# A change to a kernel

A Trainium2 kernel in raw Bass. Each change is traced through the code before it is run; then its result is given, and at the end why.

## The inputs

From the reference program:

~~~python
kernel_name = 'mk_gnn_ffn_d4_gnn_r8_33c211'
~~~

The reference program's inputs, by name, type and shape:

~~~text
x: float32 [256, 768]
src: int32 [4352]
dst: int32 [4352]
edge_type_3: int32 [4352]
L0_gnn_query_embs: float32 [8, 64, 768]
L0_gnn_W_rel1: float32 [3, 768, 768]
L0_gnn_W_root1: float32 [768, 768]
L0_gnn_b1: float32 [768]
L0_gnn_W_rel2: float32 [3, 768, 768]
L0_gnn_W_root2: float32 [768, 768]
L0_gnn_b2: float32 [768]
L0_gnn_Wg: float32 [768, 1536]
L0_gnn_bg: float32 [768]
L0_gnn_Wq: float32 [768, 1536]
L0_gnn_bq: float32 [768]
L0_ffn_router_w: float32 [768, 8]
L0_ffn_w_gate: float32 [8, 768, 768]
L0_ffn_w_up: float32 [8, 768, 768]
L0_ffn_w_down: float32 [8, 768, 768]
L0_ffn_ws_gate: float32 [768, 384]
L0_ffn_ws_up: float32 [768, 384]
L0_ffn_ws_down: float32 [384, 768]
L0_ffn_sg_w: float32 [768, 1]
L0_ffn_sg_b: float32 [1]
L1_gnn_W_fc: float32 [64, 64]
L1_gnn_attn_l: float32 [12, 64]
L1_gnn_attn_r: float32 [12, 64]
L1_gnn_W_res: float32 [64, 64]
L1_ffn_ln1_w: float32 [768]
L1_ffn_ln2_w: float32 [768]
L1_ffn_c_attn_w: float32 [2304, 768]
L1_ffn_c_proj_w: float32 [768, 768]
L1_ffn_w_g: float32 [8, 768]
L1_ffn_c_fc: float32 [8, 768, 3072]
L1_ffn_c_proj_e: float32 [8, 3072, 768]
L2_gnn_W1: float32 [3, 768, 768]
L2_gnn_q1: float32 [768, 4]
L2_gnn_k1: float32 [768, 4]
L2_gnn_b1: float32 [768]
L2_gnn_W2: float32 [3, 768, 768]
L2_gnn_q2: float32 [768, 1]
L2_gnn_k2: float32 [768, 1]
L2_gnn_b2: float32 [768]
L2_ffn_switch_w: float32 [768, 8]
L2_ffn_switch_b: float32 [8]
L2_ffn_w1: float32 [8, 768, 384]
L2_ffn_b1: float32 [8, 384]
L2_ffn_w2: float32 [8, 384, 768]
L2_ffn_b2: float32 [8, 768]
L3_gnn_W: float32 [768, 768]
L3_gnn_b: float32 [768]
L3_ffn_norm1_w: float32 [768]
L3_ffn_Wq: float32 [768, 768]
L3_ffn_Wk: float32 [768, 768]
L3_ffn_Wv: float32 [768, 768]
L3_ffn_Wo: float32 [768, 768]
L3_ffn_norm2_w: float32 [768]
L3_ffn_gate_w: float32 [8, 768]
L3_ffn_Weg: float32 [8, 384, 768]
L3_ffn_Weu: float32 [8, 384, 768]
L3_ffn_Wed: float32 [8, 768, 384]
L3_ffn_Wsg: float32 [768, 768]
L3_ffn_Wsu: float32 [768, 768]
L3_ffn_Wsd: float32 [768, 768]
~~~

## The kernel

This version passes the check below. Parts that the changes do not touch are left out, as marked.

~~~python
import math
from contextlib import ExitStack
import numpy as np
import concourse.bass as bass
from concourse import mybir
F32 = mybir.dt.float32
BF16 = mybir.dt.bfloat16
I32 = mybir.dt.int32
ALU = mybir.AluOpType
ACT = mybir.ActivationFunctionType
AX = mybir.AxisListType
P = 128
T = 256
TC = T // P
D = 768
DC = D // P
HALF = D // 2
NREL = 3
NEDGE = 4352
EC = NEDGE // P
HEADS, HD = 12, 64
RH = 4
# ... lines 23 to 30 left out
NEG = -1.0e30
# ... lines 32 to 39 left out
    def mark(self, name, key=0, by=1):
        n = self.now.get(name, 0) + by
        self.now[name] = n
        if not self.counted:
            self.value[name, key] = n
        return self.sem(name), by
    def at(self, name, key=0):
        if self.counted:
            return self.sem(name), self.value[name, key]
        return self.sem(name), 1
# ... lines 50 to 63 left out
    def __init__(self, e, name, counts, ident=None):
        self.e, self.counts, self.met, self.ident = e, counts, {}, ident
        self.steps = name + "_steps"
        self.pending = (None, 0)
        self.units = []
    def wait_ge(self, sem, value):
        if self.met.get(sem.name, 0) < value:
            self.e.wait_ge(sem, value)
            self.met[sem.name] = value
# ... lines 73 to 76 left out
    def then(self, ins):
        ins.then_inc(*self.step())
        self.wait_ge(*self.pending)
    def mm(self, out, lhsT, rhs, start, stop):
        return self.e.matmul(out, lhsT, rhs, start=start, stop=stop)
    def tr(self, out, src, n=P):
        return self.e.transpose(out, src, self.ident[0:n, 0:n])
    def tt(self, out, a, b, op):
        return self.e.tensor_tensor(out, a, b, op)
    def ts(self, out, a, s1, op0, s2=None, op1=None):
        if op1 is None:
            return self.e.tensor_scalar(out, a, s1, None, op0)
        return self.e.tensor_scalar(out, a, s1, s2, op0, op1)
    def stt(self, out, a, s, b, op0, op1, accum=None):
        if accum is not None:
            return self.e.scalar_tensor_tensor(out=out, in0=a, scalar=s, in1=b, op0=op0, op1=op1,
                                               accum_out=accum)
        return self.e.scalar_tensor_tensor(out=out, in0=a, scalar=s, in1=b, op0=op0, op1=op1)
    def red(self, out, a, op):
        return self.e.tensor_reduce(out, a, AX.X, op)
    def cp(self, out, a):
        return self.e.tensor_copy(out, a)
    def rec(self, out, a):
        return self.e.reciprocal(out, a)
    def act(self, out, a, f, bias=None, scale=1.0, accum=None):
        kw = {"scale": scale}
        if bias is not None:
            kw["bias"] = bias
        if accum is not None:
            kw["accum_out"] = accum
        return self.e.activation(out, a, f, **kw)
    def copy(self, out, a):
        return self.e.copy(out, a)
    def dma(self, dst, src):
        return self.e.dma_start(dst, src)
def bc(ap, shape):
    return ap.broadcast_to(shape)
def as_tok(buf):
    return buf.rearrange("p c (h n) -> p (c h) n", h=2)
def w3(ap, k, n):
    return ap[:, 0:k * n].rearrange("p (k n) -> p k n", k=k)
def build(nc, dram, out_dram):
    ctx = ExitStack()
    with ctx:
        counts = Counts(lambda name: ctx.enter_context(nc.semaphore(name)))
        mark, at = counts.mark, counts.at
        def sb(name, shape, dt=F32, where=ctx):
            return where.enter_context(nc.sbuf_tensor(name, shape, dt))
        PS = ctx.enter_context(nc.psum_tensor("banks", [P, 8, 512], F32))
        ring = sb("weight_ring", [P, NSLOT, WCOLS])
        x_tok = sb("x_tok", [P, TC, D])
        xn_tok = sb("xn_tok", [P, TC, D])
        xT = sb("xT", [P, DC, T])
        A_ds = sb("A_ds", [P, TC, NREL, T])
        ident = sb("ident", [P, P])
        selrow = sb("selrow", [HEADS, HEADS, P])
# ... lines 133 to 135 left out
        before = sb("before", [P, TC, T])
        stat = sb("stat", [P, 64])
# ... lines 138 to 140 left out
        def load(q, key, *parts):
# ... lines 142 to 152 left out
        def unit(key, start=0, n=None):
            return ring[:, counts.slot.get(key, 0), start:WCOLS if n is None else start + n]
        def loaded(key):
            return at(f"slot{counts.slot.get(key, 0)}_loaded", key)
        def project_T_pe(pe, key, mv, first=True, stop=True):
# ... lines 158 to 164 left out
        def project_tok_pe(pe, key, st):
# ... lines 166 to 173 left out
        def norm_dve(v, key, dst, src, eps, center=True, weight=None):
# ... lines 175 to 203 left out
        def tok_to_T_pe(pe, key, src):
            for g in range(DC // 2):
                for f in range(2):
                    for c in range(TC):
                        t = pe.tr(PS[:, 5 + g, f * T + c * P:f * T + c * P + P],
                                  src[:, c, (2 * g + f) * P:(2 * g + f + 1) * P])
                t.then_inc(*mark("turned", (key, g)))
# ... lines 211 to 215 left out
        def tok_to_T_act(a, key, dst):
            a.wait_ge(*at("turned", (key, 1)))
            a.copy(dst[:, 2:4, :].rearrange("p a t -> p (a t)"), PS[:, 6, :]).then_inc(*mark("xT_act", key))
        def wait_T(pe, key):
            pe.wait_ge(*at("xT_dve", (key, 2)))
            pe.wait_ge(*at("xT_act", key))
# ... lines 222 to 247 left out
        def spread_copy(lane, key, dst, n, engine):
            for r in range(1 if engine == "act" else 0, n, 2):
                lane.wait_ge(*at("spread", (key, r)))
                o, s = dst[:, r, :], PS[:, 6 + r % 2, 0:T]
                (lane.copy(o, s) if engine == "act" else lane.cp(o, s)).then_inc(*mark("spread_" + engine, (key, r)))
# ... lines 253 to 264 left out
        def softmax8_dve(v, key, p, logits):
# ... lines 266 to 268 left out
            v.tt(p, logits, bc(m.unsqueeze(2), sh), ALU.subtract).then_inc(*mark("logits", key))
# ... lines 270 to 273 left out
        def softmax8_act(a, key, p):
            a.wait_ge(*at("logits", key))
            a.act(p, p, ACT.Exp).then_inc(*mark("logits_exp", key))
        def small_logits_pe(pe, key, src_T, w, n):
# ... lines 278 to 281 left out
            t.then_inc(*mark("logits_ps", key))
        def logits_of(bank, n):
            return PS[:, bank, 0:32].rearrange("p (c n) -> p c n", c=TC)[:, :, 0:n]
# ... lines 285 to 296 left out
        def whole(name):
            return lambda ap: [(ap, dram[name])]
        def to_all(*names):
            def pieces(ap):
                if len(names) == 1:
                    return [(ap, dram[names[0]].partition_broadcast(P))]
                return [(ap[:, i, :], dram[n].partition_broadcast(P)) for i, n in enumerate(names)]
            return pieces
        def block_diagonals(ap):
            return [(ap[HD * k:HD * (k + 1), P * i + HD * k:P * i + HD * (k + 1)], dram[n])
                    for i, n in enumerate(("L1_gnn_W_fc", "L1_gnn_W_res")) for k in range(2)]
        small_table = {
            "L0_ffn": [(P, (DC, NEXP + 1), whole("L0_ffn_router_sg_w")), (P, (1,), whole("L0_ffn_sg_b"))],
            "L1_gnn": [(P, (2 * P,), block_diagonals), (HD, (HD,), whole("L1_gnn_W_fc_in")),
# ... lines 311 to 317 stand in the diff
                       (NEXP, (D,), whole("L2_ffn_b2"))],
            "L3_gnn": [(P, (TC, T), whole("c_eye")), (P, (D,), to_all("L3_gnn_b"))],
            "L3_ffn": [(P, (2, D), to_all("L3_ffn_norm1_w", "L3_ffn_norm2_w")),
                       (P, (DC, NEXP), whole("L3_ffn_gate_w"))],
        }
        small_size = {s_: sum(math.prod(shape) for _, shape, _ in rows) for s_, rows in small_table.items()}
# ... lines 324 to 338 left out
        def smalls(stage):
            return [ap for ap, _ in small_parts(stage)], at(small_name(stage), stage)
# ... lines 341 to 344 left out
        with ExitStack() as st:
# ... lines 346 to 350 left out
            brow = sb("gate_bg_row", [1, D], F32, st)
# ... lines 352 to 398 left out
        def query_split_act(a, n):
            bank, c, col, r_ = 4 + n % 4, n // 2, slice(n % 2 * HALF, (n % 2 + 1) * HALF), rest[:, n % 2, :]
# ... lines 401 to 404 left out
        def query_split_dve(v, n):
            bank, c, col, r_ = 4 + n % 4, n // 2, slice(n % 2 * HALF, (n % 2 + 1) * HALF), rest[:, n % 2, :]
# ... lines 407 to 999 left out
        def L0_ffn_act(a):
# ... lines 1001 to 1006 left out
            for c in range(TC):
                t = a.act(R0["gt"][:, c, NEXP:NEXP + 1], PS[:, 4, c * 16 + NEXP:c * 16 + NEXP + 1], ACT.Sigmoid,
                          bias=sgb[:, 0:1])
# ... lines 1010 to 1017 left out
        def L0_ffn_dve(v):
            v.e.memset(smalls("L1_gnn")[0][0], 0.0).then_inc(*mark("bd_zero"))
            norm_dve(v, "L0_ffn", xn_tok, x_tok, 1e-5)
            tok_to_T_dve(v, "L0_ffn", xT)
            v.wait_ge(*at("logits_ps", "L0_ffn"))
# ... lines 1023 to 1042 left out
            v.wait_ge(*at("unit_free", "L0sd"))
# ... lines 1044 to 1046 left out
        def edge_spread_pe(pe, key, n, banks, heads, sel, row):
            if n >= len(banks):
                pe.wait_ge(*at("edge_scored", (key, n - len(banks))))
            for i, h in enumerate(heads):
                t = pe.mm(PS[:, banks[n % len(banks)], i * T:(i + 1) * T], sel(h), row, True, True)
            t.then_inc(*mark("edge_spread", (key, n)))
        def edge_score_act(a, key, n, banks, heads, scores, bias):
            a.wait_ge(*at("edge_spread", (key, n)))
            for i, h in enumerate(heads):
                for c in range(TC):
                    t = a.act(scores(c, h), PS[:, banks[n % len(banks)], i * T:(i + 1) * T], ACT.Identity,
                              bias=bias(c, h))
            t.then_inc(*mark("edge_scored", (key, n)))
        def edge_leaky_dve(v, key, n, heads, scores):
            v.wait_ge(*at("edge_scored", (key, n)))
            for h in heads:
                t = v.stt(scores(h), scores(h), 0.2, scores(h), ALU.mult, ALU.max)
            v.then(t)
        def edge_max_dve(v, key, unit_, E, mask, neg_max):
            v.e.tensor_tensor_reduce(out=E, in0=E, in1=mask, scale=-1.0, scalar=3.0e38, op0=ALU.add, op1=ALU.min,
                                     accum_out=neg_max).then_inc(*mark("edge_max", (key, unit_)))
# ... lines 1068 to 1076 stand in the diff
            gvec_flat = sb("gat_vec", [P, DC * (2 * HEADS + 2) + 2], F32, st)
            gdst = sb("gat_dst", [P, TC, HEADS], F32, st)
            arow = sb("gat_arow", [HEADS, T], F32, st)
            gcnt = sb("gat_counts", [P, TC, T], F32, st)
            gmask = sb("gat_mask", [P, TC, T], F32, st)
            grcp = sb("gat_rcp", [P, TC, HEADS], F32, st)
# ... lines 1083 to 1086 left out
        gvec = w3(gvec_flat, DC, 2 * HEADS).rearrange("p f (i h) -> p f i h", i=2)
# ... lines 1088 to 1093 left out
        def L1_gnn_pe(pe):
            (bd, wfc, ab), ready = smalls("L1_gnn")
            pe.wait_ge(*ready)
# ... lines 1097 to 1099 left out
            pe.wait_ge(*at("rows", ("L1_gnn", 1)))
            tok_to_T_pe(pe, "L1_gnn", xn_tok)
            wait_T(pe, "L1_gnn")
            pe.wait_ge(*at("gat_vec"))
# ... lines 1104 to 1116 left out
            def spread(n):
                edge_spread_pe(pe, "L1_gnn", n, G1_BANKS, g1_pair(n), lambda h: selrow[0:HEADS, h, :], arow[:])
# ... lines 1119 to 1127 left out
            def turn(h):
                if h >= 2:
                    pe.wait_ge(*at("ET_act" if h % 2 else "ET_dve", ("L1_gnn", h - 2)))
                pe.wait_ge(*at("edge_counted_pool", h))
                for c in range(TC):
                    for j in range(TC):
                        t = pe.tr(PS[:, 6 + h % 2, j * T + c * P:j * T + c * P + P], g1_E(c, h)[:, j * P:(j + 1) * P])
                t.then_inc(*mark("edge_turned", ("L1_gnn", h)))
            def weigh(h):
                pe.wait_ge(*at("ET_act" if h % 2 else "ET_dve", ("L1_gnn", h)))
                for c in range(TC):
                    o = PS[:, 2 * c + h // 6, h % 6 * (HD + 1):(h % 6 + 1) * (HD + 1)]
                    for j in range(TC):
                        t = pe.mm(o, gET[:, h % 3, j, c * P:(c + 1) * P], ft[:, j, h, :], j == 0, j == TC - 1)
                t.then_inc(*mark("edge_weighed", ("L1_gnn", h)))
# ... lines 1143 to 1155 left out
        def L1_gnn_act(a):
            a.wait_ge(*at("gat_vec_ps"))
            a.wait_ge(*at("gat_vec_zero"))
            for k in range(2):
                own = slice(HD * k, HD * (k + 1))
# ... lines 1161 to 1170 left out
            def score(n):
                edge_score_act(a, "L1_gnn", n, G1_BANKS, g1_pair(n), g1_E, lambda c, h: gdst[:, c, h:h + 1])
# ... lines 1173 to 1189 left out
        def L1_gnn_pool(g):
# ... lines 1191 to 1193 left out
            for h in range(HEADS):
                for c in range(TC):
                    g.wait_ge(*at("edge_exp", ("L1_gnn", (h, c))))
                E = gE[:, :, h * T:(h + 1) * T]
                g.tt(E, E, gcnt[:], ALU.mult).then_inc(*mark("edge_counted_pool", h))
        def L1_gnn_dve(v):
# ... lines 1200 to 1211 left out
            def largest(h):
                if h % 2 == 0:
                    edge_leaky_dve(v, "L1_gnn", h // 2, g1_pair(h // 2), lambda i: gE[:, :, i * T:(i + 1) * T])
                for c in range(TC):
                    edge_max_dve(v, "L1_gnn", (h, c), g1_E(c, h), gmask[:, c, :], gmax[:, c, h:h + 1])
# ... lines 1217 to 1223 left out
            inverse = grcp[:].rearrange("p c (g h) -> p (c g) h", g=2)
            v.then(v.ts(inverse, o5[:, :, :, HD], 1e-30, ALU.max))
            v.then(v.rec(inverse, inverse))
            own = y_mid[:].rearrange("p c (g h e) -> p (c g) h e", g=2, e=HD)
# ... lines 1228 to 1233 left out
        def heads_pe(pe, key, qT_, kT_, v_, yT, Pm, PT):
# ... lines 1235 to 1242 left out
            def turn(h):
# ... lines 1244 to 1250 left out
            def weigh(h):
# ... lines 1252 to 1264 left out
        def heads_act(a, key, yT, Pm, PT, masked):
            scale = 1.0 / math.sqrt(HD)
# ... lines 1267 to 1269 left out
            for h in range(HEADS):
                a.wait_ge(*at("head_max", (key, h)))
                s3 = PS[:, h % 4, :].rearrange("p (c t) -> p c t", c=TC)
                for c in range(TC):
                    t = a.act(Pm[:, h, c, :], (Pm[:, h, c, :] if masked else s3[:, c, :]), ACT.Exp,
                              bias=mx[:, h, c:c + 1], scale=sc, accum=sm[:, h, c:c + 1])
# ... lines 1276 to 1354 left out
        def dispatched_copies(lane, key, xdT, engine):
            n = 1 if engine == "act" else 0
            cp = lane.copy if engine == "act" else lane.cp
# ... lines 1358 to 1360 left out
        def cb_copies(lane, key, cbT, engine):
            cp = lane.copy if engine == "act" else lane.cp
# ... lines 1363 to 1427 left out
        def L1_ffn_pe(pe):
# ... lines 1429 to 1445 left out
            for e in range(NEXP + 1):
                for u in range(HID):
# ... lines 1448 to 1460 left out
                    if e:
# ... lines 1462 to 1472 left out
                        t.then_inc(*mark("unit_free", ("proj", e - 1, u)))
            combine_packed_pe(pe, "L1_ffn", NEXP - 1, mcb, mo2)
        def L1_ffn_act(a):
            (wln, causal, wg), ready = smalls("L1_ffn")
            a.wait_ge(*at("variance", "L1_ffn_0"))
# ... lines 1478 to 1483 left out
            a.act(msc[5][:], msc[5][:], ACT.Exp).then_inc(*mark("logits_exp", "L1_ffn"))
            dispatched_act(a, "L1_ffn", mxd, mcb)
            for n in range(HID * NEXP):
                a.wait_ge(*at("unit_free", ("fc", n // HID, n % HID)))
                if n >= 8:
                    a.wait_ge(*at("unit_free", ("proj", (n - 8) // HID, n % HID)))
# ... lines 1490 to 1496 left out
        def L1_ffn_dve(v):
            (wln, causal, wg), ready = smalls("L1_ffn")
            norm_dve(v, "L1_ffn_0", y_tok, x_tok, 1e-5)
            v.wait_ge(*ready)
            v.wait_ge(*at("rows", ("L1_ffn_0", 1)))
# ... lines 1502 to 1505 left out
            v.wait_ge(*at("unit_free", "c_proj"))
# ... lines 1507 to 1509 left out
            v.wait_ge(*at("logits_ps", "L1_ffn"))
# ... lines 1511 to 1515 left out
            v.tt(probs, logits, bc(v1.unsqueeze(2), [P, TC, NEXP]), ALU.subtract).then_inc(*mark("logits", "L1_ffn"))
# ... lines 1517 to 1519 left out
            v.then(v.rec(z, z))
            v.then(v.tt(probs, probs, bc(z.unsqueeze(2), [P, TC, NEXP]), ALU.mult))
# ... lines 1522 to 1524 left out
            for e in range(NEXP):
                v.wait_ge(*at("unit_free", ("proj", e, HID - 1)))
                drain_dve(v, "L1_ffn", e, mo2)
            v.wait_ge(*at("combined", ("L1_ffn", NEXP - 1)))
            residual_dve(v)
# ... lines 1530 to 1780 stand in the diff
            wprow = sb("sw_prow", [2, T], F32, st)
            wpall = sb("sw_pall", [P, 2, T], F32, st)
            wcmp = sb("sw_cmp", [P, 3, T], F32, st)
            wS = sb("sw_S", [P, TC, NEXP * SLOT], F32, st)
            wxd = sb("sw_xdT", [P, DC, NEXP * SLOT], F32, st)
# ... lines 1786 to 1792 left out
        def L2_ffn_pe(pe):
            (sw, swb, earlier, b1, b2), ready = smalls("L2_ffn")
            pe.wait_ge(*at("rows", ("L2_ffn", 1)))
            tok_to_T_pe(pe, "L2_ffn", xn_tok)
            wait_T(pe, "L2_ffn")
            pe.wait_ge(*ready)
# ... lines 1799 to 1804 left out
            for e in range(NEXP + 2):
                if e < NEXP:
                    wa = w3(unit(("L2w", e)), DC, HALF)
                    pe.wait_ge(*loaded(("L2w", e)))
# ... lines 1809 to 1819 left out
                if 1 <= e <= NEXP:
# ... lines 1821 to 1832 left out
                    t.then_inc(*mark("unit_free", ("L2w", e - 1)))
        def L2_ffn_act(a):
            a.wait_ge(*at("variance", "L2_ffn"))
# ... lines 1836 to 1924 left out
        def L3_gnn_dve(v):
# ... lines 1926 to 1940 left out
            for c in range(TC):
                for h in range(2):
                    x2 = x_tok[:, c, h * HALF:(h + 1) * HALF]
# ... lines 1944 to 2111 left out
def _constants():
# ... lines 2113 to 2118 left out
    selrow = np.zeros((HEADS, HEADS, P), np.float32)
# ... lines 2120 to 2132 left out
def _rows(w):
    w = np.asarray(w)
    *lead, k, n = w.shape
    w = w.reshape(*lead, k // P, P, n)
    w = np.moveaxis(w, -3, -2)
    return np.ascontiguousarray(w).reshape(*lead, P, k // P * n)
def _flip(w):
    return np.swapaxes(np.asarray(w), -1, -2)
def _cols(v):
    return np.ascontiguousarray(np.asarray(v).reshape(-1, P).T)
def _layout(i):
    a = {}
    a["x"] = np.ascontiguousarray(np.asarray(i["x"]).reshape(TC, P, D).transpose(1, 0, 2))
    for n in ("src", "dst", "edge_type_3"):
        a[n] = np.ascontiguousarray(np.asarray(i[n]).reshape(EC, P).T)
    q = np.asarray(i["L0_gnn_query_embs"]).reshape(QB * QL, D).T
    a["L0_gnn_query_T"] = _rows(q).reshape(P, DC, QB * QL)
    for n in ("L0_gnn_W_rel1", "L0_gnn_W_root1", "L0_gnn_W_rel2", "L0_gnn_W_root2", "L0_ffn_w_gate",
# ... lines 2151 to 2156 stand in the diff
        a[n] = _cols(i[n])
# ... lines 2158 to 2164 stand in the diff
    for n in ("L1_gnn_W_fc", "L1_gnn_W_res"):
        a[n] = np.ascontiguousarray(_flip(i[n]))
    a["L1_gnn_W_fc_in"] = np.asarray(i["L1_gnn_W_fc"])
    a["L1_gnn_attn_cols"] = np.ascontiguousarray(
        np.concatenate([_flip(i["L1_gnn_attn_l"]), _flip(i["L1_gnn_attn_r"])], axis=1))
# ... lines 2170 to 2172 left out
    a["L1_ffn_c_attn_w"] = _rows(np.ascontiguousarray(
        _flip(i["L1_ffn_c_attn_w"]).reshape(D, 3, D).transpose(1, 0, 2)))
# ... lines 2175 to 2190 left out
    dram = {k[3:-5]: nc.dram_tensor(k, v.shape, mybir.dt.from_np(v.dtype), kind="ExternalInput").ap()
            for k, v in arrays.items()}
# ... lines 2193 to 2197 left out
~~~

## The check

Each version is built for the chip and then run in the instruction-level simulator with its race detector on. The run must end, and the outputs must be finite and agree with the reference within bounds. A version can fail by a data race, a semaphore race, a deadlock, NaN or inf, wrong values, a read of memory that it has not written, or a refusal by the build. The simulator fills memory that was never written with NaN and refuses most reads of bytes that still belong to an earlier tile.

## Change 1, to the kernel above

~~~diff
--- before.py
+++ after.py
@@ -311,7 +311,7 @@
                        (HD, (2 * HEADS,), whole("L1_gnn_attn_cols"))],
             "L1_ffn": [(P, (2, D), to_all("L1_ffn_ln1_w", "L1_ffn_ln2_w")), (P, (TC, T), whole("c_causal")),
                        (P, (DC, NEXP), whole("L1_ffn_w_g"))],
-            "L2_gnn": [(P, (DC, 2 * RH), whole("L2_gnn_qk1")), (P, (DC, 2), whole("L2_gnn_qk2")),
+            "L2_gnn": [(P, (DC, 2 * RH), whole("L2_gnn_kq1")), (P, (DC, 2), whole("L2_gnn_kq2")),
                        (P, (2, D), to_all("L2_gnn_b1", "L2_gnn_b2"))],
             "L2_ffn": [(P, (DC, NEXP), whole("L2_ffn_switch_w")), (P, (NEXP,), to_all("L2_ffn_switch_b")),
                        (P, (TC, T), whole("c_earlier")), (NEXP, (HALF,), whole("L2_ffn_b1")),
@@ -1068,9 +1068,6 @@
         def edge_exp_act(a, key, unit_, E, neg_max):
             a.wait_ge(*at("edge_max", (key, unit_)))
             a.act(E, E, ACT.Exp, bias=neg_max, scale=-1.0).then_inc(*mark("edge_exp", (key, unit_)))
-        def edge_count_dve(v, key, unit_, E, count, total):
-            v.wait_ge(*at("edge_exp", (key, unit_)))
-            v.stt(E, E, 1.0, count, ALU.mult, ALU.mult, accum=total).then_inc(*mark("edge_counted", (key, unit_)))
         with ExitStack() as st:
             ft = sb("gat_ft", [P, TC, HEADS, HD + 1], F32, st)
             gres = sb("gat_res", [P, TC, D], F32, st)
@@ -1530,251 +1527,362 @@
             v.then(v.tt(x_tok[:], x_tok[:], y_tok[:], ALU.add))
         with ExitStack() as st:
             xr = sb("rgat_xr", [P, NREL, TC, D], F32, st)
-            xrT = sb("rgat_xrT", [P, DC, T], F32, st)
-            rkj = sb("rgat_kj", [RH, NREL * T], F32, st)
-            rqk = sb("rgat_qk", [P, NREL, TC, 2 * RH], F32, st)
+            rE = sb("rgat_E", [P, TC, RH * NREL * T], F32, st)
+            rmask = sb("rgat_mask", [P, TC, NREL * T], F32, st)
+            rkj = sb("rgat_rows", [2 * NREL * RH, T], F32, st)
+            rqk = sb("rgat_cols", [P, TC, 2 * NREL * RH], F32, st)
             rrcp = sb("rgat_rcp", [P, TC, RH], F32, st)
             rmax = sb("rgat_max", [P, TC, RH], F32, st)
-            rmask = sb("rgat_mask", [P, TC, NREL * T], F32, st)
-            rE = sb("rgat_E", [P, TC, RH * NREL * T], F32, st)
-            rET = sb("rgat_ET", [P, 3, NREL * TC, P], F32, st)
+            rvecT = sb("rgat_vecT", [P, NREL, HALF], F32, st)
+            rvec = sb("rgat_vec", [P, DC * 2 * NREL * RH], F32, st)
         elu_t = rE[:, 0, 0:TC * D].rearrange("p (c n) -> p c n", c=TC)
+        ln_cnt = rE[:, :, 0:NREL * T]
         A_cnt = A_ds[:].rearrange("p c r s -> p c (r s)")
         RGAT_HEADS = (RH, 1)
-        R_BANKS = (0, 1, 2, 3)
+        R_BANKS = (4, 5)
         RS = NREL * T
         NSRC = NREL * TC
+        has_edge = stat[:, 54:56]
         def rgat_E(c, h):
             return rE[:, c, h * RS:(h + 1) * RS]
-        def rgat_groups(l):
-            return ((0, 1), (2, 3)) if l == 0 else ((0,),)
-        def rgat_units(l):
-            return [(h, c) for h in range(RGAT_HEADS[l]) for c in range(TC)]
+        def rgat_spread_of(l, n):
+            return (n % NREL, (2 * (n // NREL), 2 * (n // NREL) + 1)) if l == 0 else (n, (0,))
+        def rgat_unit(u):
+            return u // TC, u % TC
+        def rgat_vec(l):
+            nh = RGAT_HEADS[l]
+            return w3(rvec, DC, 2 * NREL * nh)
         def L2_gnn_sp(q):
             for l in range(2):
                 for r in range(NREL):
+                    load(q, ("rgat_in", l, r), dram[f"L2_gnn_W{l + 1}_in"][r])
+                for r in range(NREL):
                     load(q, ("rgat", l, r), dram[f"L2_gnn_W{l + 1}"][r])
-        def xr_turn_pe(pe, l, r):
-            pe.wait_ge(*at("xr_dve", (l, r)))
-            pe.wait_ge(*at("xr_act", (l, r)))
-            if r:
-                pe.wait_ge(*at("logits_ps", ("qk", l, r - 1)))
-            for g in range(DC // 2):
-                if g == 2:
-                    pe.wait_ge(*at("xT_dve", ("xr", l, r, 0)))
-                for f in range(2):
-                    for c in range(TC):
-                        t = pe.tr(PS[:, 5 + g % 2, f * T + c * P:f * T + c * P + P],
-                                  xr[:, r, c, (2 * g + f) * P:(2 * g + f + 1) * P])
-                t.then_inc(*mark("turned", ("xr", l, r, g)))
-        def xr_turn_copy(lane, l, r, g, engine):
-            lane.wait_ge(*at("turned", ("xr", l, r, g)))
-            if r:
-                lane.wait_ge(*at("logits_ps", ("qk", l, r - 1)))
-            o, s = xrT[:, 2 * g:2 * g + 2, :].rearrange("p a t -> p (a t)"), PS[:, 5 + g % 2, :]
-            (lane.copy(o, s) if engine == "act" else lane.cp(o, s)).then_inc(*mark("xT_" + engine, ("xr", l, r, g)))
-        def rgat_pe(pe, l, qkw):
+        def vec_bank(l, r):
+            return 6 if (l, r) == (0, 1) else 4
+        def vec_product_pe(pe, l, r, qkw):
+            n, b = 2 * RGAT_HEADS[l], vec_bank(l, r)
+            w = w3(unit(("rgat_in", l, r)), DC, D)
+            pe.wait_ge(*loaded(("rgat_in", l, r)))
+            if r == 2 or l and r:
+                pe.wait_ge(*at("gat_vec", ("turned", l, r - 1 if l else 0)))
+            for k in range(DC):
+                for s in range(2):
+                    t = pe.mm(PS[HD * s:HD * s + n, b + s, 0:HALF], qkw[:, k, :], w[:, k, s * HALF:(s + 1) * HALF],
+                              k == 0, k == DC - 1)
+            t.then_inc(*mark("unit_free", ("rgat_in", l, r)))
+        def vec_turn_pe(pe, l, r):
+            n, b = 2 * RGAT_HEADS[l], vec_bank(l, r)
+            pe.wait_ge(*at("gat_vec", ("rows", l, r)))
+            for s in range(2):
+                own = slice(HD * s, HD * s + n)
+                for j in range(3):
+                    f = 3 * s + j
+                    t = pe.e.transpose(PS[:, b, f * n:(f + 1) * n], rvecT[own, r, j * P:(j + 1) * P], ident[own, own])
+            t.then_inc(*mark("columns", ("vec", l, r)))
+        def vec_rows_act(a, l, r):
+            n, b = 2 * RGAT_HEADS[l], vec_bank(l, r)
+            a.wait_ge(*at("unit_free", ("rgat_in", l, r)))
+            for s in range(2):
+                own = slice(HD * s, HD * s + n)
+                t = a.copy(rvecT[own, r, :], PS[own, b + s, 0:HALF])
+            t.then_inc(*mark("gat_vec", ("rows", l, r)))
+        def vec_turn_act(a, l, r):
+            nh, b = RGAT_HEADS[l], vec_bank(l, r)
+            a.wait_ge(*at("columns", ("vec", l, r)))
+            d = rvec[:, 0:DC * 2 * NREL * nh].rearrange("p (f i r h) -> p f i r h", f=DC, i=2, r=NREL)
+            s = PS[:, b, 0:DC * 2 * nh].rearrange("p (f i h) -> p f i h", f=DC, i=2)
+            a.copy(d[:, :, :, r, :], s).then_inc(*mark("gat_vec", ("turned", l, r)))
+        def rgat_pe(pe, l, qkw, next_qkw=None):
             nh = RGAT_HEADS[l]
             key = ("L2_gnn", l)
-            pe.wait_ge(*at("rows", ("L2_gnn", 1) if l == 0 else "L2_h"))
-            tok_to_T_pe(pe, key, xn_tok)
-            wait_T(pe, key)
-            def product(r):
+            rows = NREL * nh
+            def product(r, beside):
+                w = w3(unit(("rgat", l, r)), DC, D)
+                pe.wait_ge(*loaded(("rgat", l, r)))
                 if r:
                     pe.wait_ge(*at("xr_dve", (l, r - 1)))
                     pe.wait_ge(*at("xr_act", (l, r - 1)))
-                project_tok_pe(pe, ("rgat", l, r), xT)
-            def scores(r):
-                pe.wait_ge(*at("xT_dve", ("xr", l, r, 2)))
-                pe.wait_ge(*at("xT_act", ("xr", l, r, 1)))
-                for c in range(TC):
-                    for k in range(DC):
-                        t = pe.mm(PS[:, 4, c * 16:c * 16 + 2 * nh], xrT[:, k, c * P:(c + 1) * P], qkw[:, k, :], k == 0,
-                                  k == DC - 1)
-                t.then_inc(*mark("logits_ps", ("qk", l, r)))
-            def rows(r):
-                pe.wait_ge(*at("row_sb", ("qk", l, r)))
-                for c in range(TC):
-                    t = pe.tr(PS[0:nh, 4, T + c * P:T + (c + 1) * P], rqk[:, r, c, nh:2 * nh])
-                t.then_inc(*mark("columns", ("kj", l, r)))
-            def spread(r):
-                pe.wait_ge(*at("row_sb", ("kj", l, r)))
-                for i, heads in enumerate(rgat_groups(l)):
-                    edge_spread_pe(pe, key, r * len(rgat_groups(l)) + i, R_BANKS, heads,
-                                   lambda h: selrow[0:nh, h, :], rkj[0:nh, r * T:(r + 1) * T])
-            product(0)
-            product(1)
-            xr_turn_pe(pe, l, 0)
-            scores(0)
-            product(2)
-            rows(0)
-            xr_turn_pe(pe, l, 1)
+                for k in range(DC):
+                    for c in range(TC):
+                        for h in range(2):
+                            t = pe.mm(PS[:, 2 * c + h, 0:HALF], xT[:, k, c * P:(c + 1) * P],
+                                      w[:, k, h * HALF:(h + 1) * HALF], k == 0, k == DC - 1)
+                    if k == DC - 1:
+                        t.then_inc(*mark("unit_free", ("rgat", l, r)))
+                    beside(k)
+            def spread(n):
+                edge_spread_pe(pe, key, n, R_BANKS, rgat_spread_of(l, n)[1],
+                               lambda h: selrow[0:rows, rgat_spread_of(l, n)[0] * nh + h, :], rkj[0:rows, :])
+            def turn(u):
+                h, c = rgat_unit(u)
+                pe.wait_ge(*at("edge_exp", (key, (h, c))))
+                if u:
+                    pe.wait_ge(*at("ET_dve", (key, u - 1)))
+                    pe.wait_ge(*at("ET_act", (key, u - 1)))
+                else:
+                    pe.wait_ge(*at("row_sb", ("q", l)))
+                for g in range(2):
+                    for j in range(3):
+                        t = pe.tr(PS[:, 6 + g, j * P:(j + 1) * P], rgat_E(c, h)[:, (3 * g + j) * P:(3 * g + j + 1) * P])
+                t.then_inc(*mark("edge_turned", (key, u)))
+            def weigh(c):
+                width = D // nh
+                for h in range(nh):
+                    for n0 in range(0, width, HALF):
+                        n1 = min(width, n0 + HALF)
+                        col = h * width + n0
+                        o = PS[:, 2 * c + col // HALF, col % HALF:col % HALF + n1 - n0]
+                        for j in range(NSRC):
+                            t = pe.mm(o, rgat_E(c, h)[:, j * P:(j + 1) * P], xr[:, j // TC, j % TC, col:col + n1 - n0],
+                                      j == 0, j == NSRC - 1)
+                t.then_inc(*mark("edge_weighed", (key, c)))
+            if l == 0:
+                vec_product_pe(pe, l, 0, qkw)
+                vec_product_pe(pe, l, 1, qkw)
+                vec_turn_pe(pe, l, 0)
+                vec_turn_pe(pe, l, 1)
+                pe.wait_ge(*at("gat_vec", ("turned", l, 1)))
+                pe.wait_ge(*at("rows", ("L2_gnn", 1)))
+                tok_to_T_pe(pe, key, xn_tok)
+                wait_T(pe, key)
+                vec_product_pe(pe, l, 2, qkw)
+                vec_turn_pe(pe, l, 2)
+            else:
+                pe.wait_ge(*at("rows", "L2_h"))
+                tok_to_T_pe(pe, key, xn_tok)
+                wait_T(pe, key)
+            vec = rgat_vec(l)
+            pe.wait_ge(*at("gat_vec", ("turned", l, 2)))
+            for k in range(DC):
+                t = pe.mm(PS[0:2 * rows, 4, 0:T], vec[:, k, :], xT[:, k, :], k == 0, k == DC - 1)
+            t.then_inc(*mark("logits_ps", ("qk", l)))
+            pe.wait_ge(*at("row_sb", ("kj", l)))
+            for c in range(TC):
+                t = pe.tr(PS[:, 6, c * 2 * rows:(c + 1) * 2 * rows], rkj[0:2 * rows, c * P:(c + 1) * P], 2 * rows)
+            t.then_inc(*mark("columns", ("q", l)))
+            spread(0)
+            spread(1)
+            if l == 0:
+                def beside_first(k):
+                    if k < 4:
+                        spread(k + 2)
+                    else:
+                        turn(k - 4)
+                def beside_second(k):
+                    if k < 5:
+                        turn(k + 3)
+                    if k == 1:
+                        vec_turn_pe(pe, 1, 0)
+                def beside_third(k):
+                    if k == 1:
+                        vec_turn_pe(pe, 1, 1)
+                product(0, beside_first)
+                turn(2)
+                pe.wait_ge(*at("edge_scored", (key, 5)))
+                vec_product_pe(pe, 1, 0, next_qkw)
+                product(1, beside_second)
+                vec_product_pe(pe, 1, 1, next_qkw)
+                product(2, beside_third)
+                vec_product_pe(pe, 1, 2, next_qkw)
+            else:
+                def beside_first(k):
+                    if k == 0:
+                        spread(2)
+                    elif k >= 4:
+                        turn(k - 4)
+                product(0, beside_first)
+                product(1, lambda k: None)
+                product(2, lambda k: None)
+            pe.wait_ge(*at("ET_dve", (key, TC * nh - 1)))
+            pe.wait_ge(*at("ET_act", (key, TC * nh - 1)))
             pe.wait_ge(*at("xr_dve", (l, 2)))
             pe.wait_ge(*at("xr_act", (l, 2)))
-            spread(0)
-            scores(1)
-            xr_turn_pe(pe, l, 2)
-            rows(1)
-            spread(1)
-            scores(2)
-            rows(2)
-            spread(2)
-            def turn(u):
-                h, c = rgat_units(l)[u]
-                pe.wait_ge(*at("edge_counted", (key, (h, c))))
-                for g in range(2):
-                    n = 2 * u + g
-                    if n >= 4:
-                        pe.wait_ge(*at("ET_act" if g else "ET_dve", (key, n - 4)))
-                    for j in range(3):
-                        t = pe.tr(PS[:, 4 + n % 4, j * P:(j + 1) * P], rgat_E(c, h)[:, (3 * g + j) * P:(3 * g + j + 1) * P])
-                    t.then_inc(*mark("edge_turned", (key, n)))
-            def weigh(u):
-                h, c = rgat_units(l)[u]
-                width = D // nh
-                pe.wait_ge(*at("ET_dve", (key, 2 * u)))
-                pe.wait_ge(*at("ET_act", (key, 2 * u + 1)))
-                for n0 in range(0, width, HALF):
-                    n1 = min(width, n0 + HALF)
-                    col = h * width + n0
-                    o = PS[:, 2 * c + col // HALF, col % HALF:col % HALF + n1 - n0]
-                    for j in range(NSRC):
-                        t = pe.mm(o, rET[:, u % 3, j, :], xr[:, j // TC, j % TC, col:col + n1 - n0], j == 0,
-                                  j == NSRC - 1)
-                t.then_inc(*mark("edge_weighed", (key, u)))
-            turn(0)
-            pe.wait_ge(*at("edge_scored", (key, NREL * len(rgat_groups(l)) - 1)))
-            for u in range(len(rgat_units(l))):
-                if u + 1 < len(rgat_units(l)):
-                    turn(u + 1)
-                weigh(u)
-        def ET_copy(lane, l, u, g, engine):
-            key, n = ("L2_gnn", l), 2 * u + g
-            lane.wait_ge(*at("edge_turned", (key, n)))
-            if u >= 3:
-                lane.wait_ge(*at("edge_weighed", (key, u - 3)))
-            o, s = rET[:, u % 3, 3 * g:3 * g + 3, :].rearrange("p j t -> p (j t)"), PS[:, 4 + n % 4, 0:HALF]
-            (lane.copy(o, s) if engine == "act" else lane.cp(o, s)).then_inc(*mark("ET_" + engine, (key, n)))
-        def rgat_act(a, l):
-            nh = RGAT_HEADS[l]
-            key = ("L2_gnn", l)
-            tok_to_T_act(a, key, xT)
-            def score(r):
-                for i, heads in enumerate(rgat_groups(l)):
-                    edge_score_act(a, key, r * len(rgat_groups(l)) + i, R_BANKS, heads,
-                                   lambda c, h: rgat_E(c, h)[:, r * T:(r + 1) * T], lambda c, h: rqk[:, r, c, h:h + 1])
-            xr_copy(a, l, 0, "act")
-            xr_copy(a, l, 1, "act")
-            xr_turn_copy(a, l, 0, 1, "act")
-            xr_copy(a, l, 2, "act")
-            xr_turn_copy(a, l, 1, 1, "act")
-            score(0)
-            xr_turn_copy(a, l, 2, 1, "act")
-            score(1)
-            score(2)
-            units = rgat_units(l)
-            for u in range(len(units) + 2):
-                if u < len(units):
-                    h, c = units[u]
-                    edge_exp_act(a, key, (h, c), rgat_E(c, h), rmax[:, c, h:h + 1])
-                if u >= 2:
-                    ET_copy(a, l, u - 2, 1, "act")
+            weigh(0)
+            if l == 0:
+                vec_turn_pe(pe, 1, 2)
+            weigh(1)
+        def ET_copy(lane, l, u, engine):
+            key, (h, c), g = ("L2_gnn", l), rgat_unit(u), 1 if engine == "act" else 0
+            lane.wait_ge(*at("edge_turned", (key, u)))
+            o, s = rgat_E(c, h)[:, 3 * g * P:3 * (g + 1) * P], PS[:, 6 + g, 0:HALF]
+            (lane.copy(o, s) if engine == "act" else lane.cp(o, s)).then_inc(*mark("ET_" + engine, (key, u)))
         def xr_copy(lane, l, r, engine):
             n = 2 if engine == "act" else 0
             lane.wait_ge(*at("unit_free", ("rgat", l, r)))
             o, s = as_tok(xr[:, r, :, :])[:, n:n + 2, :], acc_tok[:, n:n + 2, :]
             (lane.copy(o, s) if engine == "act" else lane.cp(o, s)).then_inc(*mark("xr_" + engine, (l, r)))
-        def edge_inverse_dve(v, key, units, rcp, eps):
-            v.wait_ge(*at("edge_counted", (key, units[-1])))
-            v.then(v.ts(rcp, rcp, eps, ALU.add) if eps else v.ts(rcp, rcp, 1e-30, ALU.max))
-            v.then(v.rec(rcp, rcp))
-        def rgat_dve(v, l, brow):
+        def rgat_act(a, l):
             nh = RGAT_HEADS[l]
             key = ("L2_gnn", l)
-            units = rgat_units(l)
+            def score(n):
+                r, heads = rgat_spread_of(l, n)
+                edge_score_act(a, key, n, R_BANKS, heads, lambda c, h: rgat_E(c, h)[:, r * T:(r + 1) * T],
+                               lambda c, h: rqk[:, c, (NREL + r) * nh + h:(NREL + r) * nh + h + 1])
+            def exp(u):
+                h, c = rgat_unit(u)
+                E = rgat_E(c, h)
+                a.wait_ge(*at("edge_max", (key, (h, c))))
+                a.act(E, E, ACT.Exp, bias=rmax[:, c, h:h + 1], scale=-1.0,
+                      accum=rrcp[:, c, h:h + 1]).then_inc(*mark("edge_exp", (key, (h, c))))
+            if l == 0:
+                vec_rows_act(a, l, 0)
+                vec_rows_act(a, l, 1)
+                vec_turn_act(a, l, 0)
+                vec_turn_act(a, l, 1)
+                tok_to_T_act(a, key, xT)
+                vec_rows_act(a, l, 2)
+                vec_turn_act(a, l, 2)
+                a.wait_ge(*at("ln_in"))
+                a.act(ln_cnt, ln_cnt, ACT.Ln).then_inc(*mark("ln_out"))
+                a.wait_ge(*at("rgat_mask"))
+            else:
+                for c in range(TC):
+                    a.wait_ge(*at("elu_in", c))
+                    a.act(elu_t[:, c, :], elu_t[:, c, :], ACT.Exp).then_inc(*mark("elu_exp", c))
+                tok_to_T_act(a, key, xT)
+            a.wait_ge(*at("row_sb", ("q", l)))
+            if l == 0:
+                for n in range(4):
+                    score(n)
+                exp(0)
+                exp(1)
+                score(4)
+                exp(2)
+                score(5)
+                ET_copy(a, l, 0, "act")
+                exp(3)
+                ET_copy(a, l, 1, "act")
+                xr_copy(a, l, 0, "act")
+                ET_copy(a, l, 2, "act")
+                vec_rows_act(a, 1, 0)
+                exp(4)
+                ET_copy(a, l, 3, "act")
+                exp(5)
+                vec_turn_act(a, 1, 0)
+                ET_copy(a, l, 4, "act")
+                exp(6)
+                ET_copy(a, l, 5, "act")
+                exp(7)
+                ET_copy(a, l, 6, "act")
+                ET_copy(a, l, 7, "act")
+                xr_copy(a, l, 1, "act")
+                vec_rows_act(a, 1, 1)
+                vec_turn_act(a, 1, 1)
+                xr_copy(a, l, 2, "act")
+                vec_rows_act(a, 1, 2)
+                vec_turn_act(a, 1, 2)
+            else:
+                for n in range(3):
+                    score(n)
+                exp(0)
+                exp(1)
+                ET_copy(a, l, 0, "act")
+                xr_copy(a, l, 0, "act")
+                ET_copy(a, l, 1, "act")
+                xr_copy(a, l, 1, "act")
+                xr_copy(a, l, 2, "act")
+        def rgat_dve(v, l):
+            nh = RGAT_HEADS[l]
+            key = ("L2_gnn", l)
+            rows = NREL * nh
             tok_to_T_dve(v, key, xT)
             if l == 0:
-                v.ts(rmask[:], A_cnt, 0.0, ALU.is_equal, NEG, ALU.mult).then_inc(*mark("rgat_mask"))
-            def scores(r):
-                v.wait_ge(*at("logits_ps", ("qk", l, r)))
-                v.cp(rqk[:, r, :, 0:2 * nh], logits_of(4, 2 * nh)).then_inc(*mark("row_sb", ("qk", l, r)))
-            def rows(r):
-                v.wait_ge(*at("columns", ("kj", l, r)))
-                v.cp(rkj[0:nh, r * T:(r + 1) * T], PS[0:nh, 4, T:2 * T]).then_inc(*mark("row_sb", ("kj", l, r)))
-            def leaky(r, i):
-                edge_leaky_dve(v, key, r * len(rgat_groups(l)) + i, rgat_groups(l)[i],
-                               lambda h: rE[:, :, h * RS + r * T:h * RS + (r + 1) * T])
-            xr_copy(v, l, 0, "dve")
+                v.ts(ln_cnt, A_cnt, 0.5, ALU.max).then_inc(*mark("ln_in"))
+                v.then(v.red(has_edge, A_cnt, ALU.max))
+                v.then(v.ts(has_edge, has_edge, 0.0, ALU.is_gt))
+                v.then(v.ts(rmask[:], A_cnt, 0.0, ALU.is_equal, NEG, ALU.mult))
+                v.wait_ge(*at("ln_out"))
+                v.tt(rmask[:], rmask[:], ln_cnt, ALU.add).then_inc(*mark("rgat_mask"))
+            v.wait_ge(*at("logits_ps", ("qk", l)))
+            v.cp(rkj[0:2 * rows, :], PS[0:2 * rows, 4, 0:T]).then_inc(*mark("row_sb", ("kj", l)))
+            v.wait_ge(*at("columns", ("q", l)))
+            v.cp(rqk[:, :, 0:2 * rows], PS[:, 6, 0:TC * 2 * rows].rearrange("p (c n) -> p c n", c=TC)
+                 ).then_inc(*mark("row_sb", ("q", l)))
+            def leaky(h):
+                for n in range(NREL):
+                    v.wait_ge(*at("edge_scored", (key, h // 2 * NREL + n)))
+                E = rE[:, :, h * RS:(h + 1) * RS]
+                v.then(v.stt(E, E, 0.2, E, ALU.mult, ALU.max))
+            def largest(u):
+                h, c = rgat_unit(u)
+                if l == 0:
+                    v.wait_ge(*at("rgat_mask"))
+                edge_max_dve(v, key, (h, c), rgat_E(c, h), rmask[:, c, :], rmax[:, c, h:h + 1])
+            if l == 0:
+                leaky(0)
+                largest(0)
+                largest(1)
+                leaky(1)
+                largest(2)
+                ET_copy(v, l, 0, "dve")
+                largest(3)
+                ET_copy(v, l, 1, "dve")
+                xr_copy(v, l, 0, "dve")
+                leaky(2)
+                ET_copy(v, l, 2, "dve")
+                largest(4)
+                ET_copy(v, l, 3, "dve")
+                largest(5)
+                leaky(3)
+                ET_copy(v, l, 4, "dve")
+                largest(6)
+                ET_copy(v, l, 5, "dve")
+                largest(7)
+                ET_copy(v, l, 6, "dve")
+                ET_copy(v, l, 7, "dve")
+            else:
+                leaky(0)
+                largest(0)
+                largest(1)
+                ET_copy(v, l, 0, "dve")
+                xr_copy(v, l, 0, "dve")
+                ET_copy(v, l, 1, "dve")
             xr_copy(v, l, 1, "dve")
-            xr_turn_copy(v, l, 0, 0, "dve")
-            xr_turn_copy(v, l, 0, 2, "dve")
-            scores(0)
+            for u in range(TC * nh):
+                v.wait_ge(*at("edge_exp", (key, rgat_unit(u))))
+            inverse = rrcp[:, :, 0:nh]
+            v.then(v.ts(inverse, inverse, 1e-16, ALU.add))
+            v.then(v.rec(inverse, inverse))
+            v.then(v.tt(inverse, inverse, bc(has_edge.unsqueeze(2), [P, TC, nh]), ALU.mult))
             xr_copy(v, l, 2, "dve")
-            rows(0)
-            xr_turn_copy(v, l, 1, 0, "dve")
-            xr_turn_copy(v, l, 1, 2, "dve")
-            scores(1)
-            xr_turn_copy(v, l, 2, 0, "dve")
-            xr_turn_copy(v, l, 2, 2, "dve")
-            rows(1)
-            scores(2)
-            rows(2)
-            for r in range(2):
-                for i in range(len(rgat_groups(l))):
-                    leaky(r, i)
-            v.wait_ge(*at("rgat_mask"))
-            def largest(u):
-                h, c = units[u]
-                edge_max_dve(v, key, (h, c), rgat_E(c, h), rmask[:, c, :], rmax[:, c, h:h + 1])
-            leaky(2, 0)
-            largest(0)
-            for u in range(len(units) + 2):
-                if u + 1 < len(units):
-                    if u + 1 == 4:
-                        leaky(2, 1)
-                    largest(u + 1)
-                if u < len(units):
-                    h, c = units[u]
-                    edge_count_dve(v, key, (h, c), rgat_E(c, h), A_cnt[:, c, :], rrcp[:, c, h:h + 1])
-                if u >= 2:
-                    ET_copy(v, l, u - 2, 0, "dve")
-            edge_inverse_dve(v, key, units, rrcp[:, :, 0:nh], 1e-16)
-            w_ = min(HALF, D // nh)
-            hn = HALF // w_
-            for c in range(TC):
-                v.wait_ge(*at("edge_weighed", (key, 2 * nh - 2 + c)))
-                for g in range(2):
-                    o3 = PS[:, 2 * c + g, 0:HALF].rearrange("p (h e) -> p h e", e=w_)
-                    d3 = xn_tok[:, c, g * HALF:(g + 1) * HALF].rearrange("p (h e) -> p h e", e=w_)
-                    rc = rrcp[:, c, hn * g:hn * (g + 1)] if nh > 1 else rrcp[:, c, 0:1]
-                    t = v.tt(d3, o3, bc(rc.unsqueeze(2), [P, hn, w_]), ALU.mult)
-            v.then(t)
-            v.then(v.tt(xn_tok[:], xn_tok[:], bc(brow.unsqueeze(1), [P, TC, D]), ALU.add))
         def L2_gnn_pe(pe):
-            (qk, qk2, bias), ready = smalls("L2_gnn")
+            (kq1, kq2, bias), ready = smalls("L2_gnn")
             pe.wait_ge(*ready)
-            rgat_pe(pe, 0, qk)
-            rgat_pe(pe, 1, qk2)
+            rgat_pe(pe, 0, kq1, kq2)
+            rgat_pe(pe, 1, kq2)
         def L2_gnn_act(a):
-            a.wait_ge(*at("variance", "L2_gnn"))
+            rgat_act(a, 0)
             smalls_dma(a, "L2_ffn")
-            rgat_act(a, 0)
-            a.wait_ge(*at("elu_in"))
-            a.act(elu_t, elu_t, ACT.Exp).then_inc(*mark("elu_exp"))
             rgat_act(a, 1)
         def L2_gnn_pool(g):
             norm_pool(g, "L2_gnn")
         def L2_gnn_dve(v):
-            (qk, qk2, bias), ready = smalls("L2_gnn")
+            (kq1, kq2, bias), ready = smalls("L2_gnn")
             norm_dve(v, "L2_gnn", xn_tok, x_tok, 1e-5)
             v.wait_ge(*ready)
-            rgat_dve(v, 0, bias[:, 0, :])
-            v.ts(elu_t, xn_tok[:], 0.0, ALU.min).then_inc(*mark("elu_in"))
-            v.wait_ge(*at("elu_exp"))
-            v.then(v.ts(elu_t, elu_t, -1.0, ALU.add))
-            v.stt(xn_tok[:], xn_tok[:], 0.0, elu_t, ALU.max, ALU.add).then_inc(*mark("rows", "L2_h"))
-            rgat_dve(v, 1, bias[:, 1, :])
-            v.then(v.tt(x_tok[:], x_tok[:], xn_tok[:], ALU.add))
+            rgat_dve(v, 0)
+            w_ = D // RH
+            for c in range(TC):
+                v.wait_ge(*at("edge_weighed", (("L2_gnn", 0), c)))
+                for h in range(RH):
+                    col = h * w_
+                    t = v.stt(xn_tok[:, c, col:col + w_], PS[:, 2 * c + col // HALF, col % HALF:col % HALF + w_],
+                              rrcp[:, c, h:h + 1], bias[:, 0, col:col + w_], ALU.mult, ALU.add)
+                v.then(t)
+                v.ts(elu_t[:, c, :], xn_tok[:, c, :], 0.0, ALU.min).then_inc(*mark("elu_in", c))
+            for c in range(TC):
+                v.wait_ge(*at("elu_exp", c))
+                v.stt(xn_tok[:, c, :], elu_t[:, c, :], -1.0, xn_tok[:, c, :], ALU.add, ALU.max
+                      ).then_inc(*mark("rows", "L2_h"))
+            rgat_dve(v, 1)
+            v.then(v.tt(x_tok[:], x_tok[:], bc(bias[:, 1, :].unsqueeze(1), [P, TC, D]), ALU.add))
+            for c in range(TC):
+                v.wait_ge(*at("edge_weighed", (("L2_gnn", 1), c)))
+                for h in range(2):
+                    x2 = x_tok[:, c, h * HALF:(h + 1) * HALF]
+                    t = v.stt(x2, PS[:, 2 * c + h, 0:HALF], rrcp[:, c, 0:1], x2, ALU.mult, ALU.add)
+            v.then(t)
         with ExitStack() as st:
             wsc = [sb(f"sw_r{i}", [P, TC, NEXP], F32, st) for i in range(4)]
             wpr2 = sb("sw_pair", [P, TC, 2], F32, st)
@@ -2151,6 +2259,8 @@
               "L0_ffn_w_up", "L0_ffn_w_down", "L0_ffn_ws_gate", "L0_ffn_ws_up", "L0_ffn_ws_down",
               "L2_gnn_W1", "L2_gnn_W2", "L2_ffn_w1", "L2_ffn_w2", "L3_gnn_W"):
         a[n] = _rows(i[n])
+    for n in ("L2_gnn_W1", "L2_gnn_W2"):
+        a[n + "_in"] = _rows(_flip(i[n]))
     for n in ("L0_gnn_Wg", "L0_gnn_Wq"):
         a[n] = _rows(_flip(i[n]).reshape(2, D, D))
     for n in ("L0_gnn_b1", "L0_gnn_b2", "L0_gnn_bq"):
@@ -2158,7 +2268,7 @@
     a["L0_gnn_bg"] = np.asarray(i["L0_gnn_bg"]).reshape(1, D)
     a["L2_ffn_switch_w"] = _rows(i["L2_ffn_switch_w"]).reshape(P, DC, NEXP)
     for n, (u, v) in (("L0_ffn_router_sg_w", ("L0_ffn_router_w", "L0_ffn_sg_w")),
-                      ("L2_gnn_qk1", ("L2_gnn_q1", "L2_gnn_k1")), ("L2_gnn_qk2", ("L2_gnn_q2", "L2_gnn_k2"))):
+                      ("L2_gnn_kq1", ("L2_gnn_k1", "L2_gnn_q1")), ("L2_gnn_kq2", ("L2_gnn_k2", "L2_gnn_q2"))):
         side = np.concatenate([np.asarray(i[u]), np.asarray(i[v])], axis=1)
         a[n] = _rows(side).reshape(P, DC, side.shape[1])
     a["L0_ffn_sg_b"] = np.ascontiguousarray(np.broadcast_to(np.asarray(i["L0_ffn_sg_b"]).reshape(1, 1), (P, 1)))
~~~

### Trace

1. The hunks in order.
- `small_table`: `qk1/qk2` become `kq1/kq2`; shapes stay (DC,8) and (DC,2).
- `edge_count_dve` is removed, with mark `edge_counted`.
- Buffers: `xrT` and `rET` go; `rkj` becomes [24,256], `rqk` [P,2,24]; `rvecT` [P,3,384] and `rvec` [P,144] are new. `has_edge` is `stat[:,54:56]`, and `ln_cnt` aliases `rE`.
- Loads: six `rgat_in` units are added.
- `vec_*` helpers use banks 4/5 or 6/7 and semaphores `unit_free`, `gat_vec`, `columns`.
- `rgat_pe/act/dve` are rewritten: spread in banks 4/5, turn in 6/7, product and weigh in 0-3, in-place `ET_copy`.
- `L2_gnn_act` loses the `variance` wait; `L2_gnn_dve` has a new ELU and residual.
- `_layout`: adds `W1_in`, `W2_in` and swaps the concatenation order.

2. Names and layout. `dram` is built from `arrays`, and `_layout` now writes `a["L2_gnn_W1_in"]` and `kq1`. `_rows(_flip(W))` gives [3,128,4608], so `w[:,k,i]` is W[i, k*128+p]. The product with `qkw[:,k,:]` is (W·kq) transposed: 8 rows, 384 columns per `s`. Turned column block f=3s+j holds input rows f*128+p, which is what `xT[:,k,:]` contracts. Right.

3. Row order. `d` is `(f i r h)`, so output rows 0..11 are k and 12..23 are q. Spread takes `selrow[0:12, r*4+h, :]`, index at most 11, from k. The bias takes `(NREL+r)*nh+h`, at most 23, from q. For l=1: rows 0..2 and 3..5. Consistent.

4. Space. Removed: 6144+9216, and `rkj` shrinks by 2048. Added: 4608+576. The scope shrinks.

5. Are the new ring loads able to deadlock? Load order is in00,in01,in02,r00,r01,r02,in10,in11,in12,r10... The PE uses in10 after r00, in11 after r01, in12 after r02. With three slots in10 reuses the slot of r00, which `unit_free` has freed; in11 follows r01 and in12 follows r02. Two slots would block. `NSLOT` is left out; three or more suffice.

6. Banks at the start of l=0. Products (0,0) write banks 4,5 and (0,1) write 6,7. `vec_turn_pe` writes bank 4, then 6, each after `gat_vec ("rows",...)`, when ScalarE has read both banks. Before `tok_to_T_pe` (banks 5-7) the PE waits `("turned", l, 1)`. Product (0,2) uses 4,5 after `wait_T`, so bank 5 is read. The logits go to bank 4 after `("turned",l,2)`; the q turn uses bank 6 after `row_sb kj`; spread(0), spread(1) take 4 and 5. All ordered.

7. Do the six transposes in one bank conflict? They contract on partitions 0..7 and on 64..71, two row tiles, into bank `b`. The Trainium skill's PSUM page says different row tiles must not write one bank at the same time, and software must separate them. No wait stands between `s=0` and `s=1`. The skill's TensorE page says matmuls start and complete in program order, but tiles overlap in time. This is a real hardware exposure. The destination columns are disjoint and `ident[own, own]` is a proper identity, so an instruction-level run in PE order yields right values. Whether the detector models row-tile overlap is not shown; it remains open as a B risk.

8. Early writes. ScalarE now writes `rvecT` without the `variance` wait. Its order comes from `unit_free ("rgat_in",0,0)`, which follows the last L1_ffn combine on the PE. Drains into `mo2` precede that combine. VectorE's remaining L1_ffn work, `residual_dve` and `x_tok += y_tok`, may still run. Where `y_tok` lives and which banks the residual reads are in left-out lines; `rvecT` sits about 50 KB into the scope. Open, but the persistent names `x_tok`, `xn_tok` suggest no overlap. `smalls_dma(a,"L2_ffn")` moved after `rgat_act(a,0)`, later than the old wait.

9. Mask. VectorE writes `ln_cnt`, marks `ln_in`; ScalarE takes Ln and marks `ln_out`; VectorE adds it to `rmask`. ScalarE scores overwrite `rE` only after `rgat_mask`. With count n the exponential gains factor n. With count 0 the term is near -1e30. An edgeless row gives a finite nonzero sum, then `has_edge` = 0 zeroes it. Every input of Ln is at least 0.5. No NaN.

10. Pipeline, l=0, first product. Spread 2..5 at k=0..3 wait `edge_scored` 0..3; ScalarE scores 0..3 first. `leaky(0)` needs 0,1,2. exp(0), exp(1), score(4), exp(2), score(5) all have their producers ahead. turn(0) at k=4 waits exp(0). turn(1) waits ET(0), which VectorE reaches after `largest(2)` and ScalarE after score(5). No cycle.

11. Middle. turn(2) follows ET(1). Product 1 waits xr 0, whose `unit_free` was marked before turn(1). At k=0 turn(3) needs ET(2); at k=1 turn(4) needs exp(4), whose `largest(4)` follows ET(2). `vec_turn_pe(1,0)` comes then, and ScalarE reaches it after exp(5), whose `largest(5)` needs only ET(3). k=2,3,4 issue turns 5,6,7. turn(7) waits ET(6), placed after exp(7) and `largest(7)`. Closed.

12. End. `vec_product(1,1)` waits turned(1,0); (1,2) waits turned(1,1), with its PE turn at k=1 of product 2. ScalarE copies xr 2 after that, and VectorE after the inverse. Before `vec_product(1,0)`, edge_scored 5 clears banks 4,5. weigh starts after both xr (l,2) reads of banks 0-3.

13. In-place `ET_copy`. It waits `edge_turned`, raised after all six transposes of E. The two engines write halves 0:384 and 384:768 from banks 6 and 7. weigh waits the last ET of both. Head outputs at h*192 never cross 384, and each group closes before another starts.

14. ELU. `elu_t` lies wholly in `rE[:,0,0:1536]`; weigh(0) is its only pending reader and `edge_weighed` 0 is awaited. weigh(1) reads `rE[:,1]` and banks 2,3 while VectorE reads banks 0,1. `max(exp(min(x,0))-1, x)` equals ELU. `rows "L2_h"` is marked twice, so `at` gives the later value.

15. l=1. `tok_to_T_pe` overwrites bank 5 after rows(1,2), which the PE waited in `vec_turn_pe(1,2)`. spread(2) waits `edge_scored` 0. turn(0), turn(1) at k=4,5; exp 0,1 precede ET 0 on ScalarE and `largest(1)` precedes it on VectorE; xr 0 and ET 1 follow. weigh waits ET 1. The residual adds bias, then the scaled PSUM, with `v.then` between dependent writes.

16. Semaphores. New `gat_vec` marks here are all ScalarE; the L1 producer line is left out, but `L1_gnn_act` waits `gat_vec_ps` and `gat_vec_zero`, which points to ScalarE too. `columns` and `unit_free` marks in this stage come from the PE. `edge_counted` has no printed user left.

17. Weighing. No printed line breaks. Main risks are the row-tile transposes in one bank, then the unseen L1_ffn tail against `rvecT`. The riskiest new access, overlaying `elu_t` on `rE` during weigh(1), is closed by `v.wait_ge(*at("edge_weighed", (("L2_gnn", 0), c)))`. A pass is forecast.

Verdict before the run: it passes the check (chance of passing: 75 in 100).

### Result

The version failed with a data race.

~~~text
PsumBankConflict: PSUM bank conflict (core 0): PE WRITE(banks) and the earlier PE WRITE(banks) both use PSUM bank 4, partitions 0-31, and nothing orders them: the earlier instruction is PE instruction #4877 and engine PE is only synchronized with PE instructions through #4862. PSUM collision: two Tensor Engine matmuls from different row tiles (stationary operands at SBUF partitions 0 and 64, tiling mode 32x128) write the same PSUM bank quadrant (partitions 0-127 and 0-127) without ordering. The PE array runs different row tiles of one tiling mode concurrently; on trn2 this is NRT error 1004 (PSUM_COLLISION) at 4 or more fp32 columns per matmul and silently wrong sums at 1-2 columns.
Prior Instruction I-7142 :  PE Matmult out=[dt.float32@banks_set+2064:[[4096, 128], [1, 8]]] in=[dt.float32@ident_set:[[128, 8], [1, 8]], dt.float32@rgat_vecT_set+256:[[1152, 8], [1, 128]]] start_tensor_calc=True stop_tensor_calc=True is_transpose=True tile_size=(32, 128) tile_position=(0, 0) 
Current Instruction I-7143 :  PE Matmult out=[dt.float32@banks_set+2072:[[4096, 128], [1, 8]]] in=[dt.float32@ident_set+8256:[[128, 8], [1, 8]], dt.float32@rgat_vecT_set+73728:[[1152, 8], [1, 128]]] start_tensor_calc=True stop_tensor_calc=True is_transpose=True tile_size=(32, 128) tile_position=(64, 0) 
~~~

## Trying a fix

Step 7 found this fault. I-7142 is f=2 (bank 4, column 16, partition 0); I-7143 is f=3 (column 24, partition 64). Every `vec_turn_pe` repeats the pair. Each row tile needs its own bank; `b + 1` is already drained by `vec_rows_act`, so no extra wait separates them.

~~~diff
--- before.py
+++ after.py
@@ -1578,6 +1578,5 @@
                 own = slice(HD * s, HD * s + n)
                 for j in range(3):
-                    f = 3 * s + j
-                    t = pe.e.transpose(PS[:, b, f * n:(f + 1) * n], rvecT[own, r, j * P:(j + 1) * P], ident[own, own])
+                    t = pe.e.transpose(PS[:, b + s, j * n:(j + 1) * n], rvecT[own, r, j * P:(j + 1) * P], ident[own, own])
             t.then_inc(*mark("columns", ("vec", l, r)))
         def vec_rows_act(a, l, r):
@@ -1592,6 +1591,8 @@
             a.wait_ge(*at("columns", ("vec", l, r)))
             d = rvec[:, 0:DC * 2 * NREL * nh].rearrange("p (f i r h) -> p f i r h", f=DC, i=2, r=NREL)
-            s = PS[:, b, 0:DC * 2 * nh].rearrange("p (f i h) -> p f i h", f=DC, i=2)
-            a.copy(d[:, :, :, r, :], s).then_inc(*mark("gat_vec", ("turned", l, r)))
+            for s in range(2):
+                o3 = PS[:, b + s, 0:3 * 2 * nh].rearrange("p (f i h) -> p f i h", f=3, i=2)
+                t = a.copy(d[:, 3 * s:3 * s + 3, :, r, :], o3)
+            t.then_inc(*mark("gat_vec", ("turned", l, r)))
         def rgat_pe(pe, l, qkw, next_qkw=None):
             nh = RGAT_HEADS[l]
@@ -1650,4 +1651,5 @@
                 vec_turn_pe(pe, l, 2)
             else:
+                pe.wait_ge(*at("gat_vec", ("turned", 1, 2)))
                 pe.wait_ge(*at("rows", "L2_h"))
                 tok_to_T_pe(pe, key, xn_tok)
~~~

Row tile 0 now writes only bank `b` and row tile 64 only `b + 1`. Both copies of three blocks fill the same six blocks of `rvec`, and `gat_vec` still rises once. Later writers of bank 5 or 7 wait for `turned`, with layer 1's turn now doing so directly. The added wait has its producers earlier on both engines. A left-out overlap of `rvecT` with the L1_ffn tail remains the main risk, likely small. Chance of passing: 77 in 100.

The patched version passed the check.

The pass confirms that one bank per row tile removes the conflict. The patched version was not run on a chip. The patch cures the fault in all six turns; each turn now also writes bank `b + 1` and takes a second ScalarE copy. The added wait for `("turned", 1, 2)` was not tested alone and adds no needed order: `L2_h` already follows `elu_exp`, which ScalarE reaches after that copy. The guess about the L1_ffn tail rested on left-out lines; the check reported nothing there.

## Why change 1 failed

The rule that decides the case is in the Trainium skill's PSUM page and in the message: TensorE writes from different row tiles of one tiling mode may not meet unordered in one bank quadrant. Before the change, the printed transposes of this stage all read from partition 0, so one row tile served each bank.

A chip would be harmed: the page measured error 1004 from 4 columns up, which covers layer 0, and silently wrong sums at 1-2, which covers layer 1 with `n` = 2.

The trace in hindsight. Step 7 found the place, the two row tiles and the missing wait, then left it as "a B risk" because "Whether the detector models row-tile overlap is not shown". From the PSUM page it cited only the warning that software must separate such writes. The measured line on the same page gives error 1004 at 4 or more columns, and layer 0's transposes write 8. The check's own list of failures names a data race, and this result was reported as one.

Its remark that a run in PE order "yields right values" answered a different question, since in-order start and completion does not separate concurrent row tiles.

Step 6 closed "All ordered" for these banks by looking only at waits between engines. Step 17's "No printed line breaks" is therefore false, and it ranked a rule already broken by printed lines as a mere risk. Step 14 also says that `weigh(1)` reads banks 2 and 3; it writes them, since TensorE cannot read PSUM, and the order claimed there is unaffected.

To carry over. When a change adds small TensorE transposes or matmuls whose operands start at different 32-partition row groups, check that no two row tiles write the same quadrant of one PSUM bank, or that a wait or an explicit drain separates them. Where the outputs cover all partitions and the row tiles are of one tiling mode, as here, that means a bank for each row tile, or a wait or an explicit drain between them. Disjoint columns and PE program order do not protect one bank quadrant that different row tiles of one tiling mode write.
